# A change to a kernel

A Trainium2 kernel in Tile for eight cores. Each change is traced through the code before it is run; then its result is given, and at the end why.

## The inputs

From the reference program:

~~~python
kernel_name = 'mk_adaln_d1_jaxref_r8_b8d599'
~~~

The reference program's inputs, by name, type and shape, before any split over the cores:

~~~text
L0_attn_x: bfloat16 [8, 1024, 128]
L0_attn_Wr: bfloat16 [128, 128]
L0_attn_Wk: bfloat16 [128, 128]
L0_attn_Wv: bfloat16 [128, 128]
L0_attn_Ww: bfloat16 [128, 128]
L0_attn_Wo: bfloat16 [128, 128]
L0_ffn_shared_gate: bfloat16 [256, 128]
L0_ffn_shared_up: bfloat16 [256, 128]
L0_ffn_shared_down: bfloat16 [128, 256]
L0_ffn_gate_w: bfloat16 [8, 128, 256]
L0_ffn_up_w: bfloat16 [8, 128, 256]
L0_ffn_down_w: bfloat16 [8, 256, 128]
L0_ffn_router_w: bfloat16 [8, 128]
L0_ffn_routing_bias: bfloat16 [8]
L0_c: bfloat16 [8, 128]
L0_wmod: bfloat16 [128, 768]
~~~

## The kernel

This version passes the check below.

~~~python
from concourse import bass, mybir
from concourse.libnrt import PhysicalAddress, get_dma_mask_from_physical, logical_to_physical_core_id
F32 = mybir.dt.float32
BF = mybir.dt.bfloat16
A = mybir.AluOpType
AF = mybir.ActivationFunctionType
ET = mybir.EngineType
D = 128
E = 8
CHUNKS = [256, 256, 256, 256]
NCH = len(CHUNKS)
BASE = [sum(CHUNKS[:k]) for k in range(NCH)]
LN_EPS = 1e-5
RMS_EPS = 1.1920928955078125e-07
def input_shard_spec():
    return {
        "L0_attn_x": (("core_a", "core_b", "hbm"), None, None),
        "L0_c": (("core_a", "core_b", "hbm"), None),
    }
def _core0(arm):
    base = arm.logical - arm.logical % 8
    return PhysicalAddress.from_phys(logical_to_physical_core_id(base, arm.node_id_4), node_id=arm.node_id_4)
def _mask_to_core0(arm, rank):
    base = arm.logical - arm.logical % 8
    return get_dma_mask_from_physical(logical_to_physical_core_id(base + rank, arm.node_id_4), _core0(arm).phys)
class Plan:
    def __init__(self, slots):
        self.ops, self.slots = [], slots
    def op(self, eng, cost, fn, r=(), w=(), alloc=None, pri=0.0, lat=None):
        self.ops.append(dict(eng=eng, cost=cost, fn=fn, r=tuple(r), w=tuple(w), alloc=alloc, pri=pri, lat=lat, id=len(self.ops)))
    def pe_time(self, t, cols, count=True):
        tick = int((t + 1800) // 3413)
        hot = self.ticks.get(tick - 1, 0) >= 3060
        rate = 0.8333 if not hot else 0.513 if self.ticks.get(tick - 2, 0) >= 3060 else 0.4167
        if count:
            self.ticks[tick] = self.ticks.get(tick, 0) + cols
        return cols * rate
    def order(self):
        self.ticks = {}
        writers, users, tag_of = {}, {}, {}
        for o in self.ops:
            for k in o["w"]:
                writers.setdefault(k, []).append(o)
            for k in o["r"] + o["w"]:
                users.setdefault(k, []).append(o)
            if o["alloc"]:
                tag_of[o["w"][-1]] = o["alloc"]
        for o in self.ops:
            o["succ"], o["ready"] = [], 0.0
        for o in self.ops:
            deps = {p["id"]: p for k in o["r"] for p in writers[k] if p is not o}
            deps.update({p["id"]: p for k in o["w"] for p in writers[k] if p["id"] < o["id"]})
            o["n"] = len(deps)
            for p in deps.values():
                p["succ"].append(o)
        free = {t: [0.0] * n for t, n in self.slots.items()}
        left = {k: len(u) for k, u in users.items()}
        last, eng_t, out = {}, {}, []
        filling, fillers = True, 0
        ready = {}
        for o in self.ops:
            if not o["n"]:
                ready.setdefault(o["eng"], []).append(o)
        while any(ready.values()):
            best = None
            for e, lst in ready.items():
                et = eng_t.get(e, 0.0)
                cand = []
                for o in lst:
                    t = max(et, o["ready"])
                    if o["alloc"]:
                        if not free[o["alloc"]]:
                            continue
                        t = max(t, min(free[o["alloc"]]) + 150)
                    cand.append((t, o))
                if not cand:
                    continue
                lim = min(t for t, _ in cand) + WINDOW
                t, o = min(((t, o) for t, o in cand if t <= lim), key=lambda a: (a[1]["pri"], a[1]["id"]))
                if best is None or t < best[0]:
                    best = (t, o)
            assert best is not None, [o["w"] for l in ready.values() for o in l][:40]
            t, o = best
            ready[o["eng"]].remove(o)
            if o["alloc"]:
                free[o["alloc"]].remove(min(free[o["alloc"]]))
            if o["eng"] == "PE" and eng_t.get("PE", 0) > WARM_FROM:
                filling = filling and o["alloc"] != "y"
                while filling and eng_t["PE"] + self.pe_time(eng_t["PE"], 128, False) + 40 <= t:
                    eng_t["PE"] += self.pe_time(eng_t["PE"], 128)
                    out.append(dict(eng="PE", fn=self.filler, start=eng_t["PE"], end=eng_t["PE"], cost=128, w=()))
                    fillers += 1
            o["start"], o["end"] = t, t + (self.pe_time(t, o["cost"]) if o["eng"] == "PE" else o["cost"])
            eng_t[o["eng"]] = o["end"]
            for p in o["succ"]:
                lat = o["lat"] if o["lat"] is not None else SAME[o["eng"]] if p["eng"] == o["eng"] else CROSS[o["eng"]]
                p["ready"] = max(p["ready"], o["end"] + lat)
                p["n"] -= 1
                if not p["n"]:
                    ready.setdefault(p["eng"], []).append(p)
            for k in set(o["r"] + o["w"]):
                left[k] -= (o["r"] + o["w"]).count(k)
                last[k] = max(last.get(k, 0.0), o["end"])
                if left[k] == 0 and k in tag_of:
                    free[tag_of[k]].append(last[k])
            out.append(o)
        assert len(out) == len(self.ops) + fillers
        return out
WINDOW = 0
FRONT_PRI = [(-8.8, 0.39), (-30.4, 0.07), (19.4, 0.32), (30.5, 0.17)]
FFN_PRI = [26.3, 34.3, 46.6, 53.2]
XN_ACT = (0, 1)
N2_ACT = (0, 2, 3)
HW_DVE = {(k, j) for k in (1, 2, 3) for j in (0, 2)}
PB = {(0, 0), (0, 1), (0, 2), (0, 3)}
SLOTS = {"fr": 3, "g": 2, "u": 2, "y": 1}
WARM_FROM = 2500
VIA = {(0, 1): 'DVE', (3, 16): 'POOL', (2, 8): 'DVE', (1, 4): 'POOL', (2, 9): 'DVE', (2, 10): 'POOL', (3, 12): 'POOL', (2, 3): 'POOL', (1, 2): 'POOL', (1, 8): 'DVE', (1, 11): 'POOL', (0, 2): 'POOL', (1, 16): 'DVE', (2, 13): 'POOL', (2, 15): 'POOL', (3, 6): 'POOL', (2, 16): 'POOL', (2, 12): 'POOL', (3, 11): 'POOL', (0, 3): 'POOL', (1, 7): 'POOL', (0, 4): 'POOL', (1, 13): 'POOL', (0, 17): 'POOL', (2, 11): 'DVE', (2, 5): 'DVE', (3, 7): 'DVE', (1, 15): 'POOL', (1, 9): 'POOL', (0, 0): 'POOL', (1, 3): 'POOL', (3, 10): 'DVE', (0, 11): 'POOL', (3, 2): 'DVE', (3, 3): 'POOL', (0, 14): 'DVE', (0, 9): 'DVE', (0, 16): 'POOL', (0, 12): 'DVE', (2, 4): 'POOL', (3, 0): 'POOL'}
SAME = {"PE": 20, "ACT": 127, "DVE": 127, "POOL": 127, "SP": 0}
CROSS = {"PE": 200, "ACT": 170, "DVE": 140, "POOL": 150, "SP": 0}
def c_act(n, ptr=0):
    return 50 + 0.836 * n + 93 * ptr
def c_dve(n):
    return 65 + 1.05 * n
def c_bf(n):
    return 70 + 0.52 * n
def c_pool(n):
    return 150 + 1.87 * n
def kernel(tc, ins, outs):
    nc = tc.nc
    out = outs[0]
    x, c = ins["L0_attn_x"], ins["L0_c"]
    PE, ACT, DVE, POOL, SP = "PE", "ACT", "DVE", "POOL", "SP"
    T = {}
    with (
        tc.sbuf_pool(name="cst", bufs=1) as cst,
        tc.sbuf_pool(name="ffn", bufs=6) as fp,
        tc.psum_pool(name="ps", bufs=2) as ps,
        tc.tile_pool(name="dr", bufs=1, space=bass.MemoryType.DRAM) as dr,
    ):
        P = Plan({**SLOTS, "hw": 3, "sl": 6, "gu": 6, "ub": 6})
        def sb(key, shape, dt):
            T[key] = cst.tile(shape, dt, name=key)
            return T[key]
        def fr(key, shape, dt):
            T[key] = ps.tile(shape, dt, name=key.rstrip("0123456789_"), tag="fr", bufs=SLOTS["fr"])
            return T[key]
        def load(name, shape, src, nbytes):
            def go():
                t = sb(name, shape, BF)
                nc.sync.dma_start(out=t[:], in_=src)
            P.op(SP, 379, go, w=[name], lat=1550 + nbytes / 350.0, pri=-100)
        def load_x(k):
            n, s = CHUNKS[k], CHUNKS[k] // 128
            load(f"x{k}", [128, s, D], x[0, BASE[k]:BASE[k] + n, :].rearrange("(p a) d -> p a d", a=s), n * 256)
        P.op(SP, 150, lambda: None, w=["begin"], lat=0, pri=-101)
        load_x(0)
        load("ccol", [128, 1], c[:, :].rearrange("o d -> d o"), 256)
        load("wmod", [128, 6 * D], ins["L0_wmod"][:, :], 196608)
        for n in ("Ww", "Wr", "Wv", "Wk"):
            load(n, [128, D], ins["L0_attn_" + n][:, :], 32768)
        load_x(1)
        load("Wo", [128, D], ins["L0_attn_Wo"][:, :], 32768)
        load("rw", [E, D], ins["L0_ffn_router_w"][:, :], 2048)
        load("rbb", [128, E], ins["L0_ffn_routing_bias"][:].rearrange("(o e) -> o e", o=1).to_broadcast([128, E]), 2048)
        for k in range(2, NCH):
            load_x(k)
        load("sg", [128, 2, D], ins["L0_ffn_shared_gate"][:, :].rearrange("(s p) h -> p s h", s=2), 65536)
        load("su", [128, 2, D], ins["L0_ffn_shared_up"][:, :].rearrange("(s p) h -> p s h", s=2), 65536)
        load("sd", [128, 256], ins["L0_ffn_shared_down"][:, :], 65536)
        for h in range(2):
            es = slice(4 * h, 4 * h + 4)
            load(f"gw{h}", [128, 4, 256], ins["L0_ffn_gate_w"][es].rearrange("e h i -> h e i"), 262144)
            load(f"uw{h}", [128, 4, 256], ins["L0_ffn_up_w"][es].rearrange("e h i -> h e i"), 262144)
            load(f"dw{h}", [128, 4, 2, D], ins["L0_ffn_down_w"][es].rearrange("e (s p) h -> p e s h", s=2), 524288)
        for e_, t_ in ((PE, 1200), (ACT, 1430), (DVE, 1000), (POOL, 1120)):
            P.op(e_, t_, lambda: None, pri=-200)
        def ones_where(t, conds):
            nc.gpsimd.memset(t, 1.0)
            for pattern, base, mult, op in conds:
                nc.gpsimd.affine_select(out=t, in_=t, compare_op=op, fill=0.0, base=base, pattern=pattern, channel_multiplier=mult)
        def mk(key, shape, dt, fn, cost, r=(), pri=0.0, eng=POOL):
            def go():
                sb(key, shape, dt)
                fn(T[key])
            P.op(eng, cost, go, r=r, w=[key], pri=pri)
        mk("mhalf", [128, 8], F32, lambda t: nc.gpsimd.memset(t[:], -0.5), 60, pri=-50)
        mk("ident", [128, 128], BF, lambda t: ones_where(t[:], [([[-1, 128]], 0, 1, A.is_equal)]), 400, pri=-49)
        mk("blk", [128, 16, 8], BF, lambda t: ones_where(t[:], [([[-8, 16], [0, 8]], 0, 1, A.is_ge), ([[8, 16], [0, 8]], 7, -1, A.is_ge)]), 600, pri=-48)
        mk("ones", [128, 1], BF, lambda t: nc.gpsimd.memset(t[:], 1.0), 60, pri=-47)
        mk("meanw", [128, 128], F32, lambda t: nc.gpsimd.memset(t[:], -1.0 / D), 120, pri=-45)
        mk("identf", [128, 128], F32, lambda t: nc.gpsimd.tensor_copy(t[:], T["ident"][:]), 200, r=["ident"], pri=-46)
        def warm():
            if "warm" not in T:
                T["warm"] = ps.tile([128, 128], F32, name="warm", tag="y", bufs=SLOTS["y"])
            nc.tensor.matmul(T["warm"][:], T["ident"][:], T["ident"][:], start=True, stop=True)
        P.filler = warm
        mk("sc", [128, 1], F32, lambda t: nc.scalar.activation(t[:], T["ccol"][:], AF.Silu), 60, r=["ccol"], eng=ACT, pri=1)
        def split(q):
            def f():
                if q == 0:
                    sb("sch", [128, 3], BF), sb("scr", [128, 2], F32)
                src = T["sc"][:] if q == 0 else T["scr"][:, q - 1:q]
                nc.vector.tensor_copy(T["sch"][:, q:q + 1], src)
                if q < 2:
                    nc.vector.tensor_tensor(out=T["scr"][:, q:q + 1], in0=src, in1=T["sch"][:, q:q + 1], op=A.subtract)
            P.op(DVE, 266 if q < 2 else 70, f, r=["sc"], w=["sch"], pri=1)
        for q in range(3):
            split(q)
        mk("schb", [128, 3, 128], BF, lambda t: nc.vector.tensor_copy(t[:], T["sch"][:].unsqueeze(2).to_broadcast([128, 3, 128])), 270, r=["sch"], eng=DVE, pri=6)
        def pm_():
            t = fr("pm", [128, 4], F32)
            for j, b in enumerate((0, 1, 3, 4)):
                for q in range(3):
                    nc.tensor.matmul(t[:, j:j + 1], T["wmod"][:, b * 128:(b + 1) * 128], T["sch"][:, q:q + 1], start=(q == 0), stop=(q == 2))
        P.op(PE, 600, pm_, r=["wmod", "sch"], w=["pm"], alloc="fr", pri=2)
        def mcol_():
            t = sb("mcol", [128, 4], F32)
            nc.vector.tensor_copy(t[:, 0:4:2], T["pm"][:, 0:4:2])
            nc.vector.tensor_scalar(out=t[:, 1:4:2], in0=T["pm"][:, 1:4:2], scalar1=1.0, scalar2=None, op0=A.add)
        P.op(DVE, 150, mcol_, r=["pm"], w=["mcol"], pri=2)
        def pg_():
            t = fr("pg", [128, 2, 128], F32)
            for j, b in enumerate((2, 5)):
                for q in range(3):
                    nc.tensor.matmul(t[:, j, :], T["schb"][:, q, :], T["wmod"][:, b * 128:(b + 1) * 128], start=(q == 0), stop=(q == 2))
        P.op(PE, 768, pg_, r=["wmod", "schb"], w=["pg"], alloc="fr", pri=7)
        def gates_a():
            nc.scalar.activation(sb("gm", [128, 2, 128], F32)[:], T["pg"][:], AF.Abs)
        P.op(ACT, 270, gates_a, r=["pg"], w=["gm"], pri=7.5)
        def gates_b():
            nc.vector.tensor_scalar(out=sb("gs", [128, 2, 128], F32)[:], in0=T["pg"][:], scalar1=0.0, scalar2=2.0, op0=A.is_ge, op1=A.mult)
        P.op(DVE, 330, gates_b, r=["pg"], w=["gs"], pri=7.5)
        def gates_c():
            t = sb("gab", [128, 2, 128], F32)
            nc.vector.tensor_scalar(out=T["gm"][:], in0=T["gm"][:], scalar1=0.25, scalar2=None, op0=A.max)
            nc.vector.scalar_tensor_tensor(out=t[:], in0=T["gs"][:], scalar=-1.0, in1=T["gm"][:], op0=A.add, op1=A.mult)
        P.op(DVE, 660, gates_c, r=["gm", "gs"], w=["gab"], pri=7.6)
        mk("gbb", [128, 2, 128], BF, lambda t: nc.gpsimd.tensor_copy(t[:], T["gab"][:, 1, :].unsqueeze(1).to_broadcast([128, 2, 128])), 330, r=["gab"], pri=10)
        def dwg(e):
            mk(f"dwg{e}", [128, 2, 128], BF, lambda t: nc.gpsimd.tensor_tensor(out=t[:], in0=T[f"dw{e // 4}"][:, e % 4], in1=T["gbb"][:], op=A.mult), 625, r=[f"dw{e // 4}", "gbb"], pri=20 + e)
        for e in range(E):
            dwg(e)
        def pw_():
            t = fr("pw", [128, 4, 128], F32)
            for j, n in enumerate(("Ww", "Wr", "Wv")):
                nc.tensor.matmul(t[:, j, :], T[n][:], T["ident"][:], start=True, stop=True)
            nc.tensor.matmul(t[:, 3, :], T["Wk"][:], T["blk"][:].rearrange("p a b -> p (a b)"), start=True, stop=True)
        P.op(PE, 512, pw_, r=["Ww", "Wr", "Wv", "Wk", "ident", "blk"], w=["pw"], alloc="fr", pri=3)
        mk("wT", [128, 4, 128], BF, lambda t: nc.scalar.copy(t[:], T["pw"][:]), 480, r=["pw"], eng=ACT, pri=3)
        def po_():
            t = fr("po", [128, 136], F32)
            nc.tensor.matmul(t[:, 0:128], T["Wo"][:], T["ident"][:], start=True, stop=True)
            nc.tensor.matmul(t[:, 128:136], T["rw"][:], T["ident"][0:8, 0:8], start=True, stop=True)
        P.op(PE, 256, po_, r=["Wo", "rw", "ident"], w=["po"], alloc="fr", pri=8)
        mk("woT", [128, 128], BF, lambda t: nc.vector.tensor_tensor(out=t[:], in0=T["po"][:, 0:128], in1=T["gab"][:, 0, :], op=A.mult), 202, r=["po", "gab"], eng=DVE, pri=8)
        mk("rwT", [128, E], F32, lambda t: nc.vector.tensor_copy(t[:], T["po"][:, 128:136]), 70, r=["po"], eng=DVE, pri=8)
        mk("rwS", [128, E], F32, lambda t: nc.vector.tensor_scalar(out=t[:], in0=T["po"][:, 128:136], scalar1=T["mcol"][:, 3:4], scalar2=None, op0=A.mult), 120, r=["po", "mcol"], eng=DVE, pri=8)
        mk("sbb", [128, 128], F32, lambda t: nc.gpsimd.tensor_copy(t[:], T["mcol"][:, 2:3].to_broadcast([128, 128])), 250, r=["mcol"], pri=9)
        def pc_():
            t = fr("pc", [128, 2, E], F32)
            nc.tensor.matmul(t[:, 0, :], T["meanw"][:], T["rwS"][:], start=True, stop=True)
            nc.tensor.matmul(t[:, 1, :], T["sbb"][:], T["rwT"][:], start=True, stop=True)
        P.op(PE, 780, pc_, r=["meanw", "rwS", "rwT", "sbb"], w=["pc"], alloc="fr", pri=9)
        mk("rwc", [128, E], F32, lambda t: nc.vector.tensor_tensor(out=t[:], in0=T["pc"][:, 0, :], in1=T["rwS"][:], op=A.add), 75, r=["pc", "rwS"], eng=DVE, pri=9)
        mk("cb8", [128, E], F32, lambda t: nc.vector.tensor_tensor(out=t[:], in0=T["pc"][:, 1, :], in1=T["rbb"][:], op=A.add), 75, r=["pc", "rbb"], eng=DVE, pri=9)
        def psh_():
            t = fr("psh", [128, 4, 128], F32)
            for s in range(2):
                nc.tensor.matmul(t[:, s, :], T["sg"][:, s, :], T["ident"][:], start=True, stop=True)
                nc.tensor.matmul(t[:, 2 + s, :], T["su"][:, s, :], T["ident"][:], start=True, stop=True)
        P.op(PE, 512, psh_, r=["sg", "su", "ident"], w=["psh"], alloc="fr", pri=12)
        mk("shT", [128, 4, 128], BF, lambda t: nc.scalar.copy(t[:], T["psh"][:]), 480, r=["psh"], eng=ACT, pri=12)
        def psd_():
            t = fr("psd", [128, 2, 128], F32)
            for s in range(2):
                nc.tensor.matmul(t[:, s, :], T["sd"][:, s * 128:(s + 1) * 128], T["ident"][:], start=True, stop=True)
        P.op(PE, 256, psd_, r=["sd", "ident"], w=["psd"], alloc="fr", pri=13)
        mk("sdT", [128, 2, 128], BF, lambda t: nc.vector.tensor_tensor(out=t[:], in0=T["psd"][:], in1=T["gab"][:, 1, :].unsqueeze(1).to_broadcast([128, 2, 128]), op=A.mult), 335, r=["psd", "gab"], eng=DVE, pri=13)
        def front(k, p0, dp):
            n, s = CHUNKS[k], CHUNKS[k] // 128
            pri = [p0]
            xk = f"x{k}"
            small = n <= 256
            def q(name):
                return f"{name}_{k}"
            def X(name):
                return T[q(name)]
            def tile_of(key, shape, dt, psum=False):
                if q(key) not in T:
                    (fr if psum else sb)(q(key), shape, dt)
                return X(key)
            def names(r):
                res = []
                for i in r:
                    if i.endswith("*"):
                        res += [f"{q(i[1:-1])}.{a}" for a in range(s)]
                    else:
                        res.append(q(i[1:]) if i[0] == "." else i)
                return res
            def add(eng, cost, key, shape, dt, fn, r, psum=False, off=0.0):
                pri[0] += dp
                def go():
                    fn(tile_of(key, shape, dt, psum))
                P.op(eng, cost, go, r=names(r), w=[q(key)], alloc="fr" if psum else None, pri=pri[0] + off)
            def each(eng, cost, key, shape, dt, fn, r, off=0.0):
                pri[0] += dp
                for a in range(s):
                    def go(a=a):
                        fn(tile_of(key, shape, dt), a)
                    P.op(eng, cost, go, r=[f"{q(i[1:-1])}.{a}" if i.endswith("@") else names([i])[0] for i in r], w=[f"{q(key)}.{a}"], pri=pri[0] + off + 0.01 * a)
            def stats(pre, src, r):
                each(DVE, 202, pre + "s", [128, s, 6], F32, lambda t, a: nc.vector.bn_stats(out=t[:, a, :], in_=src(a)), r)
                each(DVE, 75, pre, [128, s, 2], F32, lambda t, a: nc.vector.bn_aggr(out=t[:, a, :], in_=X(pre + "s")[:, a, :]), [f".{pre}s@"])
            def rstd(key, src, eps, r):
                add(DVE, 70, key + "v", [128, s], F32, lambda t: nc.vector.tensor_scalar(out=t[:], in0=src(), scalar1=eps, scalar2=None, op0=A.add), r)
                power(key)
            def power(key):
                add(POOL, 334 + 165 * s, key, [128, s], F32, lambda t: nc.gpsimd.tensor_tensor(out=t[:], in0=X(key + "v")[:], in1=T["mhalf"][:, 0:s], op=A.pow), [f".{key}v", "mhalf"])
            def norm(key, src, mv, rs, r, on_act):
                if on_act:
                    add(DVE, 70, key + "b", [128, s], F32, lambda t: nc.vector.scalar_tensor_tensor(
                        out=t[:], in0=X(mv)[:, :, 0], scalar=-1.0, in1=X(rs)[:], op0=A.mult, op1=A.mult), [f".{mv}*", "." + rs])
                    each(ACT, 343, key, [128, s, D], BF, lambda t, a: nc.scalar.activation(
                        t[:, a, :], src(a), AF.Identity, bias=X(key + "b")[:, a:a + 1], scale=X(rs)[:, a:a + 1]), r + ["." + key + "b", "." + rs])
                else:
                    each(DVE, 245, key, [128, s, D], BF, lambda t, a: nc.vector.tensor_scalar(
                        out=t[:, a, :], in0=src(a), scalar1=X(mv)[:, a, 0:1], scalar2=X(rs)[:, a:a + 1], op0=A.subtract, op1=A.mult), r + [f".{mv}@", "." + rs])
            def transposed(key, src, dt, idn, cost, off=0.0):
                def f(t):
                    for a in range(s):
                        nc.tensor.transpose(t[:, a, :], X(src)[:, a, :], T[idn][:])
                add(PE, cost * s, key, [128, s, 128], dt, f, [f".{src}*", idn], True, off)
            stats("mv1", lambda a: T[xk][:, a, :], [xk])
            rstd("rs1", lambda: X("mv1")[:, :, 1], LN_EPS, [".mv1*"])
            norm("xn", lambda a: T[xk][:, a, :], "mv1", "rs1", [xk], k in XN_ACT)
            transposed("pt", "xn", BF, "ident", 128)
            add(ACT, c_act(n, 2), "h1", [128, 128, s], BF,
                lambda t: nc.scalar.activation(t[:], X("pt")[:].rearrange("p a t -> p t a"), AF.Identity, bias=T["mcol"][:, 0:1], scale=T["mcol"][:, 1:2]), [".pt", "mcol"])
            def projs(key, j0, cnt, off=0.0):
                def f(t):
                    for j in range(cnt):
                        nc.tensor.matmul(t[:, j, :], T["wT"][:, j0 + j, :], X("h1")[:].rearrange("p t a -> p (t a)"), start=True, stop=True)
                add(PE, n * cnt, key, [128, cnt, n], F32, f, [".h1", "wT"], True, off)
            def tanh(key, src, cnt):
                add(ACT, c_act(cnt * n), key, [128, cnt, n], F32, lambda t: nc.scalar.activation(t[:], X(src)[:], AF.Tanh, scale=0.5), ["." + src])
            if small:
                projs("pwr", 0, 2)
                tanh("th", "pwr", 2)
                projs("pvk", 2, 2)
                ops4 = [("th", 0), ("th", 1), ("pvk", 0), ("pvk", 1)]
            else:
                projs("pw1", 0, 1)
                tanh("thw", "pw1", 1)
                projs("pv1", 2, 1)
                projs("pk1", 3, 1)
                ops4 = [("thw", 0), ("thr", 0), ("pv1", 0), ("pk1", 0)]
            (thw, jw), (thr, jr), (pv, jv), (pk, jk) = ops4
            add(POOL, 110 + n, "ww", [128, n], F32, lambda t: nc.gpsimd.tensor_scalar(out=t[:], in0=X(thw)[:, jw, :], scalar1=0.495, scalar2=0.495, op0=A.mult, op1=A.add), ["." + thw])
            add(ACT, c_act(n), "vv", [128, n], BF, lambda t: nc.scalar.copy(t[:], X(pv)[:, jv, :]), ["." + pv])
            add(DVE, c_dve(n), "vk", [128, n], F32, lambda t: nc.vector.tensor_tensor(out=t[:], in0=X(pk)[:, jk, :], in1=X("vv")[:], op=A.mult), [".vv", "." + pk])
            if not small:
                projs("pr1", 1, 1)
                tanh("thr", "pr1", 1)
            add(DVE, 100 + 2.1 * n, "ss", [128, n], F32, lambda t: nc.vector.tensor_tensor_scan(
                out=t[:], data0=X("ww")[:], data1=X("vk")[:], initial=(0.0 if k == 0 else T[f"ss_{k - 1}"][:, CHUNKS[k - 1] - 1:CHUNKS[k - 1]]),
                op0=A.mult, op1=A.add), [".ww", ".vk"] + ([f"ss_{k - 1}"] if k else []))
            add(DVE, c_dve(n), "oo", [128, n], BF, lambda t: nc.vector.scalar_tensor_tensor(out=t[:], in0=X(thr)[:, jr, :], scalar=1.0, in1=X("ss")[:], op0=A.add, op1=A.mult), [".ss", "." + thr])
            add(ACT, c_act(n), "sq", [128, n], BF, lambda t: nc.scalar.activation(t[:], X("oo")[:], AF.Square), [".oo"])
            def slot(name, a):
                return X(name)[:].rearrange("p (t a) -> p a t", a=s)[:, a, :]
            def pa(t):
                for a in range(s):
                    nc.tensor.matmul(t[:, a, :], slot("oo", a), T["woT"][:], start=True, stop=True)
            add(PE, 128 * s, "pa", [128, s, D], F32, pa, [".oo", "woT"], True)
            def pq(t):
                for a in range(s):
                    nc.tensor.matmul(t[:, a:a + 1], slot("sq", a), T["ones"][:], start=True, stop=True)
            add(PE, 30 * s, "pq", [128, s], F32, pq, [".sq", "ones"], True)
            add(DVE, 75, "rmv", [128, s], F32, lambda t: nc.vector.tensor_scalar(out=t[:], in0=X("pq")[:], scalar1=1.0 / D, scalar2=4.0 * RMS_EPS, op0=A.mult, op1=A.add), [".pq"])
            power("rm")
            each(DVE, 263, "x2", [128, s, D], F32, lambda t, a: nc.vector.scalar_tensor_tensor(
                out=t[:, a, :], in0=X("pa")[:, a, :], scalar=X("rm")[:, a:a + 1], in1=T[xk][:, a, :], op0=A.mult, op1=A.add), [".pa", ".rm", xk])
            stats("mv2", lambda a: X("x2")[:, a, :], [".x2@"])
            rstd("rs2", lambda: X("mv2")[:, :, 1], LN_EPS, [".mv2*"])
            transposed("px", "x2", F32, "identf", 256, 1.2 * dp)
            add(ACT, c_act(n), "x2T", [128, n], F32, lambda t: nc.scalar.copy(t[:], X("px")[:].rearrange("p a t -> p (a t)")), [".px"], off=1.2 * dp)
            def pl(t):
                for a in range(s):
                    nc.tensor.matmul(t[:, a, :], X("x2T")[:, a * 128:(a + 1) * 128], T["rwc"][:], start=True, stop=True)
            add(PE, 391 * s, "pl", [128, s, E], F32, pl, [".x2T", "rwc"], True, off=dp)
            norm("n2", lambda a: X("x2")[:, a, :], "mv2", "rs2", [".x2@"], k in N2_ACT)
            transposed("pn", "n2", BF, "ident", 128, -3 * dp)
            add(ACT, c_act(n, 2), "hT", [128, n], BF,
                lambda t: nc.scalar.activation(t[:], X("pn")[:].rearrange("p a t -> p (a t)"), AF.Identity, bias=T["mcol"][:, 2:3], scale=T["mcol"][:, 3:4]), [".pn", "mcol"], off=-3 * dp)
            add(DVE, 85, "lg1", [128, s, E], F32, lambda t: nc.vector.tensor_tensor(out=t[:], in0=X("pl")[:], in1=X("rs2")[:].unsqueeze(2).to_broadcast([128, s, E]), op=A.mult), [".pl", ".rs2"])
            add(DVE, 85, "lg2", [128, s, E], F32, lambda t: nc.vector.tensor_tensor(out=t[:], in0=X("lg1")[:], in1=T["cb8"][:].unsqueeze(1).to_broadcast([128, s, E]), op=A.add), [".lg1", "cb8"])
            add(DVE, 77, "lg", [128, s, E], F32, lambda t: nc.vector.tensor_scalar(out=t[:], in0=X("lg2")[:], scalar1=1e-30, scalar2=None, op0=A.add), [".lg2"])
            add(ACT, 107, "sl8", [128, s, E], F32, lambda t: nc.scalar.activation(t[:], X("lg")[:], AF.Silu), [".lg"])
            add(DVE, 169, "rl", [128, s, E], F32, lambda t: nc.vector.reciprocal(t[:], X("lg")[:]), [".lg"])
            P.op(POOL, 60, lambda: nc.gpsimd.memset(tile_of("pr", [128, s, 14], F32)[:, :, 8:14], -1.0), w=[q("pr0")], pri=1 + 0.1 * k)
            P.op(POOL, 60, lambda: nc.gpsimd.memset(tile_of("top", [128, s, 8], F32)[:, :, 2:8], -1.0), w=[q("top0")], pri=1 + 0.1 * k)
            add(DVE, 85, "pr", [128, s, 14], F32, lambda t: nc.vector.tensor_tensor(out=t[:, :, 0:8], in0=X("sl8")[:], in1=X("rl")[:], op=A.mult), [".sl8", ".rl", ".pr0"])
            each(DVE, 77, "m8", [128, s, 8], F32, lambda t, a: nc.vector.max(out=t[:, a, :], in_=X("pr")[:, a, 0:8]), [".pr"])
            add(DVE, 70, "top", [128, s, 8], F32, lambda t: nc.vector.tensor_copy(t[:, :, 0:2], X("m8")[:, :, 0:2]), [".m8*", ".top0"])
            add(DVE, 71, "den", [128, s], F32, lambda t: nc.vector.tensor_tensor(out=t[:], in0=X("m8")[:, :, 0], in1=X("m8")[:, :, 1], op=A.add), [".m8*"])
            each(DVE, 83, "rep", [128, s, 14], F32, lambda t, a: nc.vector.match_replace(out=t[:, a, :], in_to_replace=X("top")[:, a, :], in_values=X("pr")[:, a, :], imm_value=0.0), [".top", ".pr"])
            add(DVE, 81, "rden", [128, s], F32, lambda t: nc.vector.reciprocal(t[:], X("den")[:]), [".den"])
            add(DVE, 85, "sel", [128, s, E], F32, lambda t: nc.vector.tensor_tensor(out=t[:], in0=X("pr")[:, :, 0:8], in1=X("rep")[:, :, 0:8], op=A.subtract), [".pr", ".rep*"])
            add(DVE, 85, "wt", [128, E, s], BF, lambda t: nc.vector.tensor_tensor(
                out=t[:].rearrange("p e a -> p a e"), in0=X("sel")[:], in1=X("rden")[:].unsqueeze(2).to_broadcast([128, s, E]), op=A.mult), [".sel", ".rden"])
            if any((k, j) not in PB for j in range(4)):
                add(PE, 160, "pwt", [E * s, 128], BF, lambda t: nc.tensor.transpose(t[:], X("wt")[:].rearrange("p e a -> p (e a)"), T["ident"][:]), [".wt", "ident"], True)
                add(ACT, 160, "wts", [E * s, 128], BF, lambda t: nc.scalar.copy(t[:], X("pwt")[:]), [".pwt"])
                def wd():
                    T[q("wd")] = dr.tile([E * s, 128], BF, name=q("wd"))
                    nc.sync.dma_start(out=T[q("wd")][:], in_=X("wts")[:])
                P.op(SP, 379, wd, r=[q("wts")], w=[q("wd")], lat=1600, pri=pri[0])
                def wb():
                    t = sb(q("wbc"), [128, E, n], BF)
                    nc.sync.dma_start(
                        out=t[:], in_=X("wd")[:, :].rearrange("(o e) t -> o (e t)", o=1).to_broadcast([128, E * n]).rearrange("p (e t) -> p e t", e=E))
                P.op(SP, 379, wb, r=[q("wd")], w=[q("wbc")], lat=1550 + 6.2 * n, pri=pri[0])
        def ffn(k, p0):
            n, s = CHUNKS[k], CHUNKS[k] // 128
            hT = f"hT_{k}"
            units = [(e, hs) for e in range(-1, E) for hs in ([(0, 1)] if n <= 256 else [(0,), (1,)])]
            for i, (e, hs) in enumerate(units):
                pri = p0 + i
                u_ = f"{k}_{i}"
                hw = f"hw_{k}_{e}" if e >= 0 else hT
                m = len(hs)
                if e >= 0 and hs[0] == 0 and e % 2 == 0:
                    def share(t, e=e):
                        for j in range(2):
                            T[f"hw_{k}_{e + j}"] = t[:, j, :]
                    keys = [f"hw_{k}_{e}", f"hw_{k}_{e + 1}"]
                    if (k, e // 2) in PB:
                        def pb(e=e):
                            t = fr(f"pb_{k}_{e}", [128, 2, n], F32)
                            for j in range(2):
                                for a in range(s):
                                    nc.tensor.matmul(t[:, j, a * 128:(a + 1) * 128], T[f"wt_{k}"][:, e + j, a:a + 1].to_broadcast([128, 128]), T["ident"][:], start=True, stop=True)
                        P.op(PE, 2 * s * 128, pb, r=[f"wt_{k}", "ident"], w=[f"pb_{k}_{e}"], alloc="fr", pri=pri - 2.5)
                        def hw2(e=e):
                            t = fp.tile([128, 2, n], BF, name="hw", tag=f"hw{n}")
                            nc.vector.tensor_tensor(out=t[:], in0=T[f"pb_{k}_{e}"][:], in1=T[hT][:].unsqueeze(1).to_broadcast([128, 2, n]), op=A.mult)
                            share(t, e)
                        P.op(DVE, c_dve(2 * n), hw2, r=[f"pb_{k}_{e}", hT], w=keys, alloc="hw", pri=pri - 2)
                    else:
                        on_dve = (k, e // 2) in HW_DVE
                        def mkhw(e=e, on_dve=on_dve):
                            t = fp.tile([128, 2, n], BF, name="hw", tag=f"hw{n}")
                            (nc.vector if on_dve else nc.gpsimd).tensor_tensor(
                                out=t[:], in0=T[f"wbc_{k}"][:, e:e + 2, :], in1=T[hT][:].unsqueeze(1).to_broadcast([128, 2, n]), op=A.mult)
                            share(t, e)
                        P.op(DVE if on_dve else POOL, c_bf(2 * n) if on_dve else c_pool(2 * n), mkhw, r=[hT, f"wbc_{k}"], w=keys, alloc="hw", pri=pri - 3)
                def gmm(i=i, e=e, hs=hs, u_=u_, m=m):
                    t = T["g" + u_] = ps.tile([128, m, n], F32, name="g", tag="g", bufs=SLOTS["g"])
                    for j, h in enumerate(hs):
                        l = T["shT"][:, h, :] if e < 0 else T[f"gw{e // 4}"][:, e % 4, h * 128:(h + 1) * 128]
                        nc.tensor.matmul(t[:, j, :], l, T[hT][:], start=True, stop=True)
                P.op(PE, n * m, gmm, r=[hT, "shT" if e < 0 else f"gw{e // 4}"], w=["g" + u_], alloc="g", pri=pri)
                def umm(i=i, e=e, hs=hs, u_=u_, m=m, hw=hw):
                    t = T["u" + u_] = ps.tile([128, m, n], F32, name="u", tag="u", bufs=SLOTS["u"])
                    for j, h in enumerate(hs):
                        l = T["shT"][:, 2 + h, :] if e < 0 else T[f"uw{e // 4}"][:, e % 4, h * 128:(h + 1) * 128]
                        nc.tensor.matmul(t[:, j, :], l, T[hw] if e >= 0 else T[hw][:], start=True, stop=True)
                P.op(PE, n * m, umm, r=[hw, "shT" if e < 0 else f"uw{e // 4}"], w=["u" + u_], alloc="u", pri=pri + 0.1)
                def silu(u_=u_, m=m):
                    t = T["sl" + u_] = fp.tile([128, m, n], BF, name="sl")
                    nc.scalar.activation(t[:], T["g" + u_][:], AF.Silu)
                P.op(ACT, c_act(n * m), silu, r=["g" + u_], w=["sl" + u_], alloc="sl", pri=pri + 0.2)
                via = VIA.get((k, i))
                via_act = via is not None
                if via_act:
                    def ub(u_=u_, m=m):
                        t = T["ub" + u_] = fp.tile([128, m, n], BF, name="ub")
                        nc.scalar.copy(t[:], T["u" + u_][:])
                    P.op(ACT, c_act(n * m), ub, r=["u" + u_], w=["ub" + u_], alloc="ub", pri=pri + 0.25)
                def gu(u_=u_, m=m, via=via, via_act=via_act):
                    t = T["gu" + u_] = fp.tile([128, m, n], BF, name="gu")
                    (nc.gpsimd if via == POOL else nc.vector).tensor_tensor(out=t[:], in0=T[("ub" if via_act else "u") + u_][:], in1=T["sl" + u_][:], op=A.mult)
                P.op(via or DVE, {None: c_dve(n * m), DVE: c_bf(n * m), POOL: c_pool(n * m)}[via], gu, r=[("ub" if via_act else "u") + u_, "sl" + u_], w=["gu" + u_], alloc="gu", pri=pri + 0.3)
                def down(i=i, e=e, hs=hs, u_=u_):
                    if i == 0:
                        T[f"y{k}"] = ps.tile([128, s, D], F32, name="y", tag="y", bufs=SLOTS["y"])
                    for j, h in enumerate(hs):
                        r_ = T["sdT"][:, h, :] if e < 0 else T[f"dwg{e}"][:, h, :]
                        for a in range(s):
                            nc.tensor.matmul(
                                T[f"y{k}"][:, a, :], T["gu" + u_][:, j, a * 128:(a + 1) * 128], r_,
                                start=(i == 0 and j == 0 and a == 0), stop=(i == len(units) - 1 and j == len(hs) - 1 and a == s - 1))
                P.op(PE, n * m, down, r=["gu" + u_, "sdT" if e < 0 else f"dwg{e}"], w=[f"y{k}"], alloc="y" if i == 0 else None, pri=pri + 0.4)
            pend = p0 + len(units)
            def fin():
                nc.vector.tensor_tensor(out=ysend[:, BASE[k] // 128:BASE[k] // 128 + s], in0=T[f"y{k}"][:], in1=T[f"x2_{k}"][:], op=A.add)
            P.op(DVE, c_dve(n), fin, r=[f"y{k}"] + [f"x2_{k}.{a}" for a in range(s)], w=[f"ysend{k}"], pri=pend)
        ysend = cst.tile([128, 8, D], BF, name="ysend")
        yall = cst.tile([128, 7, 8, D], BF, name="yall")
        def post(k, cc):
            def sl_(j):
                return slice(BASE[j] // 128, BASE[j] // 128 + CHUNKS[j] // 128)
            def go():
                for arm in tc.SwitchCoreId([ET.Pool, ET.SP]):
                    rank = arm.logical % 8
                    if rank == 0:
                        if k == 0:
                            cc.wait_entry_barrier(synchronizes=[yall[:]])
                        n = sum(bin(_mask_to_core0(arm, r)).count("1") for r in range(1, 8))
                        for j in ([k - 1] if k else []) + ([k] if k == NCH - 1 else []):
                            a = CHUNKS[j] // 128
                            rows = slice(BASE[j], BASE[j] + CHUNKS[j])
                            nc.sync.dma_start(out=out[0, rows, :].rearrange("(p a) d -> p (a d)", a=a), in_=ysend[:, sl_(j)].rearrange("p a d -> p (a d)"))
                            cc.wait_inc(cc.sems[j], n, acquire=[yall[:, :, sl_(j)]])
                            nc.sync.dma_start(
                                out=out[1:8, rows, :].rearrange("r (p a) d -> p r (a d)", a=a), in_=yall[:, :, sl_(j)].rearrange("p r a d -> p r (a d)"))
                    else:
                        dst = _core0(arm)
                        cc.remote_dma(
                            yall[:, rank - 1, sl_(k)].rearrange("p a d -> p (a d)"), ysend[:, sl_(k)].rearrange("p a d -> p (a d)"),
                            remote_sem=cc.sems[k], pid=dst.pnc, routing_id=dst.rid, dma_engine_mask=_mask_to_core0(arm, rank))
            P.op(POOL, 200, go, r=[f"ysend{j}" for j in range(k + 1)], w=[f"sent{k}"], pri=0)
        with tc.collective(replica_groups=[list(range(8))], shared_outs=[yall[:]], sems=NCH) as cc:
            for k in range(NCH):
                front(k, *FRONT_PRI[k])
            for k in range(NCH):
                ffn(k, FFN_PRI[k])
                post(k, cc)
            plan = P.order()
            with tc.manual_schedule(engines={ET.PE, ET.Activation, ET.DVE, ET.Pool, ET.SP}):
                for o in plan:
                    o["fn"]()
~~~

## The check

Each version is built for the chip and then run in the instruction-level simulator with its race detector on. The run must end, and the outputs must be finite and agree with the reference within bounds. A version can fail by a data race, a semaphore race, a deadlock, NaN or inf, wrong values, a read of memory that it has not written, or a refusal by the build. The simulator fills memory that was never written with NaN and refuses most reads of bytes that still belong to an earlier tile. Tile gives a tile its slot at its first write; tiles of one tag take their slots in the order in which the code first writes them, while other ready work may be reordered; a deadlock over slots is found when the kernel is built. The race detector takes semaphore waits and drains, with what follows from them, as order. Queue order serves between TensorE's matmuls and transposes, except in the row-tile case below; on another engine it does not order a compute instruction's write after an earlier compute instruction's read, whatever the distance. It also counts as data races, when nothing orders them, two engines on one PSUM bank and 32-partition quadrant, reads included; two matmuls from different row tiles of one tiling mode into one bank and quadrant; and two Pool instructions in which different Q7 cores both read or both write the same 16 partitions, the cores being counted from each operand's start partition. A wait on an engine's compute instruction covers its earlier compute instructions. Most reads of SBUF or PSUM bytes last written under another tensor's name are refused, padding included.

## Change 1, to the kernel above

~~~diff
--- before.py
+++ after.py
@@ -26,14 +26,13 @@
 class Plan:
     def __init__(self, slots):
         self.ops, self.slots = [], slots
-    def op(self, eng, cost, fn, r=(), w=(), alloc=None, pri=0.0, lat=None):
-        self.ops.append(dict(eng=eng, cost=cost, fn=fn, r=tuple(r), w=tuple(w), alloc=alloc, pri=pri, lat=lat, id=len(self.ops)))
-    def pe_time(self, t, cols, count=True):
+    def op(self, eng, cost, fn, r=(), w=(), alloc=None, pri=0.0, lat=None, cnt=None):
+        self.ops.append(dict(eng=eng, cost=cost, fn=fn, r=tuple(r), w=tuple(w), alloc=alloc, pri=pri, lat=lat, cnt=cost if cnt is None else cnt, id=len(self.ops)))
+    def pe_time(self, t, cols, count):
         tick = int((t + 1800) // 3413)
         hot = self.ticks.get(tick - 1, 0) >= 3060
         rate = 0.8333 if not hot else 0.513 if self.ticks.get(tick - 2, 0) >= 3060 else 0.4167
-        if count:
-            self.ticks[tick] = self.ticks.get(tick, 0) + cols
+        self.ticks[tick] = self.ticks.get(tick, 0) + count
         return cols * rate
     def order(self):
         self.ticks = {}
@@ -86,11 +85,11 @@
                 free[o["alloc"]].remove(min(free[o["alloc"]]))
             if o["eng"] == "PE" and eng_t.get("PE", 0) > WARM_FROM:
                 filling = filling and o["alloc"] != "y"
-                while filling and eng_t["PE"] + self.pe_time(eng_t["PE"], 128, False) + 40 <= t:
-                    eng_t["PE"] += self.pe_time(eng_t["PE"], 128)
+                while filling and eng_t["PE"] + self.pe_time(eng_t["PE"], 128, 0) + 40 <= t:
+                    eng_t["PE"] += self.pe_time(eng_t["PE"], 128, 128)
                     out.append(dict(eng="PE", fn=self.filler, start=eng_t["PE"], end=eng_t["PE"], cost=128, w=()))
                     fillers += 1
-            o["start"], o["end"] = t, t + (self.pe_time(t, o["cost"]) if o["eng"] == "PE" else o["cost"])
+            o["start"], o["end"] = t, t + (self.pe_time(t, o["cost"], o["cnt"]) if o["eng"] == "PE" else o["cost"])
             eng_t[o["eng"]] = o["end"]
             for p in o["succ"]:
                 lat = o["lat"] if o["lat"] is not None else SAME[o["eng"]] if p["eng"] == o["eng"] else CROSS[o["eng"]]
@@ -134,11 +133,11 @@
     T = {}
     with (
         tc.sbuf_pool(name="cst", bufs=1) as cst,
-        tc.sbuf_pool(name="ffn", bufs=6) as fp,
+        tc.sbuf_pool(name="ffn", bufs=10) as fp,
         tc.psum_pool(name="ps", bufs=2) as ps,
         tc.tile_pool(name="dr", bufs=1, space=bass.MemoryType.DRAM) as dr,
     ):
-        P = Plan({**SLOTS, "hw": 3, "sl": 6, "gu": 6, "ub": 6})
+        P = Plan({**SLOTS, "hw": 6, "sl": 10, "gu": 10, "ub": 6})
         def sb(key, shape, dt):
             T[key] = cst.tile(shape, dt, name=key)
             return T[key]
@@ -213,7 +212,7 @@
             for j, b in enumerate((0, 1, 3, 4)):
                 for q in range(3):
                     nc.tensor.matmul(t[:, j:j + 1], T["wmod"][:, b * 128:(b + 1) * 128], T["sch"][:, q:q + 1], start=(q == 0), stop=(q == 2))
-        P.op(PE, 600, pm_, r=["wmod", "sch"], w=["pm"], alloc="fr", pri=2)
+        P.op(PE, 600, pm_, r=["wmod", "sch"], w=["pm"], alloc="fr", pri=2, cnt=12)
         def mcol_():
             t = sb("mcol", [128, 4], F32)
             nc.vector.tensor_copy(t[:, 0:4:2], T["pm"][:, 0:4:2])
@@ -261,7 +260,7 @@
             t = fr("pc", [128, 2, E], F32)
             nc.tensor.matmul(t[:, 0, :], T["meanw"][:], T["rwS"][:], start=True, stop=True)
             nc.tensor.matmul(t[:, 1, :], T["sbb"][:], T["rwT"][:], start=True, stop=True)
-        P.op(PE, 780, pc_, r=["meanw", "rwS", "rwT", "sbb"], w=["pc"], alloc="fr", pri=9)
+        P.op(PE, 780, pc_, r=["meanw", "rwS", "rwT", "sbb"], w=["pc"], alloc="fr", pri=9, cnt=64)
         mk("rwc", [128, E], F32, lambda t: nc.vector.tensor_tensor(out=t[:], in0=T["pc"][:, 0, :], in1=T["rwS"][:], op=A.add), 75, r=["pc", "rwS"], eng=DVE, pri=9)
         mk("cb8", [128, E], F32, lambda t: nc.vector.tensor_tensor(out=t[:], in0=T["pc"][:, 1, :], in1=T["rbb"][:], op=A.add), 75, r=["pc", "rbb"], eng=DVE, pri=9)
         def psh_():
@@ -298,11 +297,11 @@
                     else:
                         res.append(q(i[1:]) if i[0] == "." else i)
                 return res
-            def add(eng, cost, key, shape, dt, fn, r, psum=False, off=0.0):
+            def add(eng, cost, key, shape, dt, fn, r, psum=False, off=0.0, cnt=None):
                 pri[0] += dp
                 def go():
                     fn(tile_of(key, shape, dt, psum))
-                P.op(eng, cost, go, r=names(r), w=[q(key)], alloc="fr" if psum else None, pri=pri[0] + off)
+                P.op(eng, cost, go, r=names(r), w=[q(key)], alloc="fr" if psum else None, pri=pri[0] + off, cnt=cnt)
             def each(eng, cost, key, shape, dt, fn, r, off=0.0):
                 pri[0] += dp
                 for a in range(s):
@@ -313,8 +312,7 @@
                 each(DVE, 202, pre + "s", [128, s, 6], F32, lambda t, a: nc.vector.bn_stats(out=t[:, a, :], in_=src(a)), r)
                 each(DVE, 75, pre, [128, s, 2], F32, lambda t, a: nc.vector.bn_aggr(out=t[:, a, :], in_=X(pre + "s")[:, a, :]), [f".{pre}s@"])
             def rstd(key, src, eps, r):
-                add(DVE, 70, key + "v", [128, s], F32, lambda t: nc.vector.tensor_scalar(out=t[:], in0=src(), scalar1=eps, scalar2=None, op0=A.add), r)
-                power(key)
+                add(POOL, 334 + 165 * s, key, [128, s], F32, lambda t: nc.gpsimd.tensor_scalar(out=t[:], in0=src(), scalar1=eps, scalar2=-0.5, op0=A.add, op1=A.pow), r)
             def power(key):
                 add(POOL, 334 + 165 * s, key, [128, s], F32, lambda t: nc.gpsimd.tensor_tensor(out=t[:], in0=X(key + "v")[:], in1=T["mhalf"][:, 0:s], op=A.pow), [f".{key}v", "mhalf"])
             def norm(key, src, mv, rs, r, on_act):
@@ -330,7 +328,7 @@
                 def f(t):
                     for a in range(s):
                         nc.tensor.transpose(t[:, a, :], X(src)[:, a, :], T[idn][:])
-                add(PE, cost * s, key, [128, s, 128], dt, f, [f".{src}*", idn], True, off)
+                add(PE, cost * s, key, [128, s, 128], dt, f, [f".{src}*", idn], True, off, 128 * s)
             stats("mv1", lambda a: T[xk][:, a, :], [xk])
             rstd("rs1", lambda: X("mv1")[:, :, 1], LN_EPS, [".mv1*"])
             norm("xn", lambda a: T[xk][:, a, :], "mv1", "rs1", [xk], k in XN_ACT)
@@ -357,8 +355,7 @@
                 ops4 = [("thw", 0), ("thr", 0), ("pv1", 0), ("pk1", 0)]
             (thw, jw), (thr, jr), (pv, jv), (pk, jk) = ops4
             add(POOL, 110 + n, "ww", [128, n], F32, lambda t: nc.gpsimd.tensor_scalar(out=t[:], in0=X(thw)[:, jw, :], scalar1=0.495, scalar2=0.495, op0=A.mult, op1=A.add), ["." + thw])
-            add(ACT, c_act(n), "vv", [128, n], BF, lambda t: nc.scalar.copy(t[:], X(pv)[:, jv, :]), ["." + pv])
-            add(DVE, c_dve(n), "vk", [128, n], F32, lambda t: nc.vector.tensor_tensor(out=t[:], in0=X(pk)[:, jk, :], in1=X("vv")[:], op=A.mult), [".vv", "." + pk])
+            add(DVE, c_dve(n), "vk", [128, n], F32, lambda t: nc.vector.tensor_tensor(out=t[:], in0=X(pk)[:, jk, :], in1=X(pv)[:, jv, :], op=A.mult), ["." + pv, "." + pk])
             if not small:
                 projs("pr1", 1, 1)
                 tanh("thr", "pr1", 1)
@@ -388,7 +385,7 @@
             def pl(t):
                 for a in range(s):
                     nc.tensor.matmul(t[:, a, :], X("x2T")[:, a * 128:(a + 1) * 128], T["rwc"][:], start=True, stop=True)
-            add(PE, 391 * s, "pl", [128, s, E], F32, pl, [".x2T", "rwc"], True, off=dp)
+            add(PE, 391 * s, "pl", [128, s, E], F32, pl, [".x2T", "rwc"], True, off=dp, cnt=32 * s)
             norm("n2", lambda a: X("x2")[:, a, :], "mv2", "rs2", [".x2@"], k in N2_ACT)
             transposed("pn", "n2", BF, "ident", 128, -3 * dp)
             add(ACT, c_act(n, 2), "hT", [128, n], BF,
@@ -443,14 +440,14 @@
                                     nc.tensor.matmul(t[:, j, a * 128:(a + 1) * 128], T[f"wt_{k}"][:, e + j, a:a + 1].to_broadcast([128, 128]), T["ident"][:], start=True, stop=True)
                         P.op(PE, 2 * s * 128, pb, r=[f"wt_{k}", "ident"], w=[f"pb_{k}_{e}"], alloc="fr", pri=pri - 2.5)
                         def hw2(e=e):
-                            t = fp.tile([128, 2, n], BF, name="hw", tag=f"hw{n}")
+                            t = fp.tile([128, 2, n], BF, name="hw", tag=f"hw{n}", bufs=6)
                             nc.vector.tensor_tensor(out=t[:], in0=T[f"pb_{k}_{e}"][:], in1=T[hT][:].unsqueeze(1).to_broadcast([128, 2, n]), op=A.mult)
                             share(t, e)
                         P.op(DVE, c_dve(2 * n), hw2, r=[f"pb_{k}_{e}", hT], w=keys, alloc="hw", pri=pri - 2)
                     else:
                         on_dve = (k, e // 2) in HW_DVE
                         def mkhw(e=e, on_dve=on_dve):
-                            t = fp.tile([128, 2, n], BF, name="hw", tag=f"hw{n}")
+                            t = fp.tile([128, 2, n], BF, name="hw", tag=f"hw{n}", bufs=6)
                             (nc.vector if on_dve else nc.gpsimd).tensor_tensor(
                                 out=t[:], in0=T[f"wbc_{k}"][:, e:e + 2, :], in1=T[hT][:].unsqueeze(1).to_broadcast([128, 2, n]), op=A.mult)
                             share(t, e)
@@ -475,7 +472,7 @@
                 via_act = via is not None
                 if via_act:
                     def ub(u_=u_, m=m):
-                        t = T["ub" + u_] = fp.tile([128, m, n], BF, name="ub")
+                        t = T["ub" + u_] = fp.tile([128, m, n], BF, name="ub", bufs=6)
                         nc.scalar.copy(t[:], T["u" + u_][:])
                     P.op(ACT, c_act(n * m), ub, r=["u" + u_], w=["ub" + u_], alloc="ub", pri=pri + 0.25)
                 def gu(u_=u_, m=m, via=via, via_act=via_act):
@@ -491,11 +488,11 @@
                             nc.tensor.matmul(
                                 T[f"y{k}"][:, a, :], T["gu" + u_][:, j, a * 128:(a + 1) * 128], r_,
                                 start=(i == 0 and j == 0 and a == 0), stop=(i == len(units) - 1 and j == len(hs) - 1 and a == s - 1))
-                P.op(PE, n * m, down, r=["gu" + u_, "sdT" if e < 0 else f"dwg{e}"], w=[f"y{k}"], alloc="y" if i == 0 else None, pri=pri + 0.4)
+                P.op(PE, n * m, down, r=["gu" + u_, "sdT" if e < 0 else f"dwg{e}"] + ([f"y{k}"] if i else []) + ([f"y{k}.{j}" for j in range(1, i)] if i == len(units) - 1 else []), w=[f"y{k}" if i == 0 else f"y{k}.{i}"], alloc="y" if i == 0 else None, pri=pri + 0.4)
             pend = p0 + len(units)
             def fin():
                 nc.vector.tensor_tensor(out=ysend[:, BASE[k] // 128:BASE[k] // 128 + s], in0=T[f"y{k}"][:], in1=T[f"x2_{k}"][:], op=A.add)
-            P.op(DVE, c_dve(n), fin, r=[f"y{k}"] + [f"x2_{k}.{a}" for a in range(s)], w=[f"ysend{k}"], pri=pend)
+            P.op(DVE, c_dve(n), fin, r=[f"y{k}", f"y{k}.{len(units) - 1}"] + [f"x2_{k}.{a}" for a in range(s)], w=[f"ysend{k}"], pri=pend)
         ysend = cst.tile([128, 8, D], BF, name="ysend")
         yall = cst.tile([128, 7, 8, D], BF, name="yall")
         def post(k, cc):
~~~

### Trace

1. Hunks in order.
- `Plan.op` gains `cnt`. `pe_time` takes a count, used only for the planner's clock model.
- The filler calls and the `o["end"]` line follow the new signature.
- Pool `ffn` goes to `bufs=10`. Planner slots become `hw` 6, `sl` 10, `gu` 10, `ub` 6.
- `pm_`, `pc_`, `pl` and `transposed` pass `cnt`; `add` forwards it.
- `rstd` loses its VectorE add and becomes one GpSimd `tensor_scalar` (add, then pow -0.5). The tiles `rs1v` and `rs2v` disappear.
- The ScalarE copy `vv` (PSUM to SBUF bf16) disappears. `vk` now reads `X(pv)[:, jv, :]` directly.
- `hw` and `ub` tiles get an explicit `bufs=6`.
- `down` gets new keys: `y{k}` for unit 0 and `y{k}.{i}` for the others. The last unit reads all of them, and `fin` reads `y{k}` and the last key.

2. Count plumbing. `cnt=cost if cnt is None else cnt` gives every operation a number, and `transposed` passes `128 * s` positionally after `off`, which is the `cnt` position. `pe_time(..., 128, 0)` adds zero to a tick and so still only probes. These values move filler counts and the planned order, but not what an operation reads or writes. Closed.

3. Fillers and the `y` slot. Does a changed filler count let `warm` write the bank after `y0` has it? `filling = filling and o["alloc"] != "y"` turns filling off for good at the first `y` allocation, which is unit 0 of some chunk. Units 1 to 8 read `y{k}`, so none comes before it. `warm` is written only before that point, and its slot then passes to `y`. Closed.

4. SBUF. The tile sizes are `[128, 2, 256]` bf16, 1024 bytes per partition. `sl` and `gu` each grow by 4 tiles, 8 KiB in all; `hw` and `ub` stay at 6. The ffn pool totals 6 + 10 + 10 + 6 = 32 KiB. The constants and weights are about 30 KiB, the four fronts about 14 KiB each, `yall` 14 KiB and `ysend` 2 KiB. That is about 135 KiB, far below the usable 208 KiB. Closed.

5. Slots of `hw`. The planner frees a slot by `tag_of[o["w"][-1]]`, hence by the second key, `hw_k_{e+1}`. With 3 planned and 6 real there was slack; now the numbers are equal. Can `umm` of `e+1` come before `umm` of `e`? Both become ready from the same producer, read the same `uw{e//4}` (e even), and take the same `u` slots. The sort key is `(pri, id)`, and e has the lower priority value, so e is placed first. The release by the second key is therefore not early. Closed.

6. Slots of `sl` and `gu`. For `sl` the last user is `gu`, and for `gu` it is `down`; the planner frees them there. Ten planned equals ten real. The `y` tag has one slot, so chunk 1's units can hold `gu` tiles until `fin` of chunk 0. One chunk has 9 units (e from -1 to 7), so a waiting chunk no longer fills all ten slots. The full greedy order cannot be formed by hand, but nothing printed shows a cycle.

7. `down` reordering. Unit 0 writes `y{k}` with `start=(i == 0 and j == 0 and a == 0)`. Units 1, 4 and 7, say, may now run in any order after it. The tile is `[128, 2, 128]` F32, 1024 bytes in one bank. The one start clears the bits of the whole bank; the first write at `a=1` finds them clear and overwrites, and that is within unit 0. Every later unit adds. Unit 8 reads `y{k}.1` to `y{k}.7`, so it is the last and carries the stop. `fin` reads `y{k}.8`, which exists because `len(units) - 1` is 8. The tag is freed through `y{k}`, whose users include `fin`. Closed by these reads.

8. `rstd`. The new line reads `X("mv1")[:, :, 1]`, F32 in SBUF written by `bn_aggr`, with keys `.mv1*` expanded to `mv1_k.0` and `mv1_k.1`. GpSimd touches no PSUM here, and start partition 0 keeps each Q7 core on its own 16 partitions. The result (var + eps)^-0.5 equals the earlier two steps. No line still reads `rs1v` or `rs2v`; `power("rm")` still has its own `rmv`, and `mhalf` remains written. Closed.

9. `vk` operands. The new line is
`nc.vector.tensor_tensor(out=t[:], in0=X(pk)[:, jk, :], in1=X(pv)[:, jv, :], op=A.mult)`.
For n = 256, `small` is true in all four chunks, and `ops4` gives `("pvk", 0)` for pv and `("pvk", 1)` for pk. `projs("pvk", 2, 2)` allocates with `psum=True`: `[128, 2, 256]` F32, one 2 KiB bank. So in0 is columns 256 to 511 and in1 columns 0 to 255, both PSUM. Is this a legal operand pair? The Trainium skill's PSUM page allows a VectorE instruction at most one tensor input from PSUM; given two, the second is read as zeros, with no error reported. The exceptions, pointer scalars and the match pairs, do not cover `tensor_tensor`. The removed `vv` copy was what put the second operand in SBUF. The suspicion stands.

10. Effect of zeros. `vk` = pk × 0 = 0 for every token. Chunk 0's scan starts with `initial` 0.0 and adds zeros, so `ss_0` is 0; chunks 1 to 3 inherit 0. `oo` = (thr + 1) × 0 = 0, `sq` = 0, and `pq` = 0. `rmv` is 4 × RMS_EPS, which is positive, so the power is finite. `pa` is 0, so `x2 = pa * rm + x` equals x. The attention branch, which should be an RMS-normalised, gated term, vanishes from every row. Nothing becomes NaN, and the residual, the FFN input and the routing are all wrong but finite.

11. Order around `vk`. Its reads are now `pvk` alone, listed twice. The planner's `left` count uses `.count(k)`, so the double entry balances. The `fr` slot is released after `vk`, and the PE-to-DVE order is a tracked dependency. One engine reads the bank, so there is no bank conflict. No race arises here.

12. Weighing. The slot, keying and `rstd` changes close. The two PSUM inputs of `vk` are met on every core, in every chunk, on every schedule. By the stated behaviour the instruction runs and yields zeros, so the forecast is a finite output that misses the attention term. A refusal of the operand pair at build is the second possibility; no printed line shows such a check, and the Trainium skill does not state one for this rule.

Verdict before the run: it gives wrong values (chance of passing: 13 in 100).

### Result

The version was refused by the build.

~~~text
AssertionError: tensor_scalar on nc.gpsimd: op0=add and op1=pow must each be one of bypass, add, subtract, mult, max, min, is_equal, is_gt, is_ge, is_le, is_lt, the Pool engine's TENSOR_SCALAR op set (neuron-cc: NCC_IXCG966 "Instruction engine check failed (Pool)"; a bit-vector op pair is a Vector-engine-only form there, NCC_IBIR766). not_equal and the bit-vector ops run on nc.vector.tensor_scalar; divide, pow, mod and abs_max on neither engine's tensor_scalar
~~~

## Trying a fix

The message names `tensor_scalar on nc.gpsimd` with `op0=add and op1=pow`, and pow is outside the Pool set it lists. Of the printed GpSimd `tensor_scalar` calls, `ww` uses mult and add; only `rstd` passes `op1=A.pow`, so the rewritten line there set off the refusal at the first `rs1` built. Pow on GpSimd passed before as `tensor_tensor` against `mhalf`, in `power`. The repair must supply var + eps to `power` without returning the add to VectorE: a Pool `tensor_scalar` with the mult, add pair of `ww`. A second fault stands behind it, found in step 9: `vk` takes both tensor inputs from the PSUM tile `pvk`. The `vv` copy into SBUF has to return.

~~~diff
--- before.py
+++ after.py
@@ -313,5 +313,6 @@
                 each(DVE, 75, pre, [128, s, 2], F32, lambda t, a: nc.vector.bn_aggr(out=t[:, a, :], in_=X(pre + "s")[:, a, :]), [f".{pre}s@"])
             def rstd(key, src, eps, r):
-                add(POOL, 334 + 165 * s, key, [128, s], F32, lambda t: nc.gpsimd.tensor_scalar(out=t[:], in0=src(), scalar1=eps, scalar2=-0.5, op0=A.add, op1=A.pow), r)
+                add(POOL, 160, key + "v", [128, s], F32, lambda t: nc.gpsimd.tensor_scalar(out=t[:], in0=src(), scalar1=1.0, scalar2=eps, op0=A.mult, op1=A.add), r)
+                power(key)
             def power(key):
                 add(POOL, 334 + 165 * s, key, [128, s], F32, lambda t: nc.gpsimd.tensor_tensor(out=t[:], in0=X(key + "v")[:], in1=T["mhalf"][:, 0:s], op=A.pow), [f".{key}v", "mhalf"])
@@ -356,5 +357,6 @@
             (thw, jw), (thr, jr), (pv, jv), (pk, jk) = ops4
             add(POOL, 110 + n, "ww", [128, n], F32, lambda t: nc.gpsimd.tensor_scalar(out=t[:], in0=X(thw)[:, jw, :], scalar1=0.495, scalar2=0.495, op0=A.mult, op1=A.add), ["." + thw])
-            add(DVE, c_dve(n), "vk", [128, n], F32, lambda t: nc.vector.tensor_tensor(out=t[:], in0=X(pk)[:, jk, :], in1=X(pv)[:, jv, :], op=A.mult), ["." + pv, "." + pk])
+            add(ACT, c_act(n), "vv", [128, n], BF, lambda t: nc.scalar.copy(t[:], X(pv)[:, jv, :]), ["." + pv])
+            add(DVE, c_dve(n), "vk", [128, n], F32, lambda t: nc.vector.tensor_tensor(out=t[:], in0=X(pk)[:, jk, :], in1=X("vv")[:], op=A.mult), [".vv", "." + pk])
             if not small:
                 projs("pr1", 1, 1)
~~~

Both Pool operations of `rstd` now use forms that the passing kernel already built, and Tile orders the pow after the add on `rs1v` and `rs2v`. With `vv` in SBUF, `vk` has one PSUM input. The restored tiles take about 2 KiB per partition, well inside the space. What remains is the planner: the new order, ten `gu` slots and the freer `down` order could still meet a slot cycle, which seems unlikely. Chance of passing: 85 in 100.

The patched version passed the check.

The run confirms that the pair `A.mult`, `A.add` builds on GpSimd and that the outputs agree with the reference; the patched version was not run on a chip. The patch cures the fault and keeps the epsilon add off VectorE. The message did not demand the latter: the old VectorE add before `power` would also have avoided the refused pair. It gives up the fusion into one Pool instruction and the removal of the `vv` copy. No run tested the `vv` hunk alone, so the need for it is not proven by a run.

## Why change 1 failed

The rule comes from the message: each op of a GpSimd `tensor_scalar` has to be in a fixed set. Before the change, `power` took the power as a `tensor_tensor` against `mhalf`, a form outside that rule. The second fault rests on the Trainium skill's PSUM page: a VectorE instruction takes at most one tensor input from PSUM. Before the change, `vv` kept the second operand of `vk` in SBUF.

On a chip. The build refuses this version, so no program exists and nothing reaches a chip.

The trace in hindsight. Step 8 went wrong. It took the new `rstd` line, checked memory, partitions and arithmetic, and wrote "The result (var + eps)^-0.5 equals the earlier two steps", closing it. Whether the engine's `tensor_scalar` accepts `op1=A.pow` was never asked. The printed code gave a hint: the old kernel spent a VectorE add, a memset tile `mhalf` and a `tensor_tensor` on the same formula. That hint raises the question; the op set itself stands in no line above the message.

Steps 9 and 10 describe a second fault that the skill supports. The patched version does not have it, since `vv` is back in SBUF. Step 12 repeated step 8's error in "The slot, keying and `rstd` changes close"; it ranked the `vk` fault first and expected finite wrong values. The build stopped on the other line, so what the check makes of the `vk` pair was not seen.

Step 6 left the slot order open; the patched version keeps those slot counts, and it built and passed.

To carry over. When a change fuses two instructions into one GpSimd `tensor_scalar`, check each op against the set that engine accepts for that instruction; `pow` being used in `tensor_tensor` does not carry over.
